# A change to a kernel

A Trainium2 kernel in raw Bass. Each change is traced through the code before it is run; then its result is given, and at the end why.

## The inputs

From the reference program:

~~~python
kernel_name = 'mk_conv_preact_d2_conv_nchw256_r2_5adcac'
_drawn_inputs = setup_inputs
def setup_inputs(seed: int=0):
    np.random.seed(seed)
    _w = jnp.asarray
    def _rec_inputs():
        import jax
        import jax.numpy as jnp
        _gk = jax.random.key(seed)
        x = -0.0003929 + 0.9999 * jax.random.normal(jax.random.fold_in(_gk, 1), (16, 128, 32, 32), jnp.float32)
        return x
    x = _rec_inputs()
    def _L0_conv_setup():
        import jax, jax.numpy as jnp
        import numpy as np
        from jax import lax
        BN_EPS = 1e-05
        key = jax.random.key(seed)
        ks = jax.random.split(key, 4)
        B, C1, H, W = (16, 128, 32, 32)
        E, C2, K = (4, 128, 3)
        x = jax.random.normal(ks[0], (B, C1, H, W), dtype=jnp.float32)
        w_route = jax.random.normal(ks[1], (E, C1), dtype=jnp.float32) * 0.02
        b_route = jnp.zeros((E,), dtype=jnp.float32)
        w_experts = jax.random.normal(ks[2], (E, C2, C1, K, K), dtype=jnp.float32) * 0.02
        bn_gamma = jnp.ones((C2,), dtype=jnp.float32)
        bn_beta = jnp.zeros((C2,), dtype=jnp.float32)
        bn_mean = jnp.zeros((C2,), dtype=jnp.float32)
        bn_var = jnp.ones((C2,), dtype=jnp.float32)
        return {'x': x, 'w_route': w_route, 'b_route': b_route, 'w_experts': w_experts, 'bn_gamma': bn_gamma, 'bn_beta': bn_beta, 'bn_mean': bn_mean, 'bn_var': bn_var}
    _L0_conv_all = _L0_conv_setup()
    _L0_conv_in = {k: v for k, v in _L0_conv_all.items() if k in ('w_route', 'b_route', 'w_experts', 'bn_gamma', 'bn_beta', 'bn_mean', 'bn_var')}
    del _L0_conv_all
    def _L1_conv_setup():
        import jax, jax.numpy as jnp
        import numpy as np
        key = jax.random.key(seed)
        kx, kw = jax.random.split(key)
        x = jax.random.normal(kx, (32, 128, 56, 56), dtype=jnp.float32)
        W = jax.random.normal(kw, (128, 128, 3, 3), dtype=jnp.float32)
        return {'x': x, 'W': W}
    _L1_conv_all = _L1_conv_setup()
    _L1_conv_in = {k: v for k, v in _L1_conv_all.items() if k in ('W',)}
    del _L1_conv_all
    return {'x': x, 'L0_conv_w_route': _L0_conv_in['w_route'], 'L0_conv_b_route': _L0_conv_in['b_route'], 'L0_conv_w_experts': _L0_conv_in['w_experts'], 'L0_conv_bn_gamma': _L0_conv_in['bn_gamma'], 'L0_conv_bn_beta': _L0_conv_in['bn_beta'], 'L0_conv_bn_mean': _L0_conv_in['bn_mean'], 'L0_conv_bn_var': _L0_conv_in['bn_var'], 'L1_conv_W': _L1_conv_in['W']}
def setup_inputs(seed=0):
    import zlib
    import numpy as np
    out = dict(_drawn_inputs(seed))
    spreads = {'L0_conv_b_route': (0.0, 0.381),
     'L0_conv_bn_gamma': (1.0, 0.2),
     'L0_conv_bn_beta': (0.0, 0.1),
     'L0_conv_bn_mean': (0.0, 0.1),
     'L0_conv_bn_var': (1.0, 0.2)}
    factors = {'L0_conv_w_route': 52.774}
    for name, (base, spread) in spreads.items():
        noise = np.random.default_rng([zlib.crc32(name.encode()), seed]).standard_normal(out[name].shape)
        drawn = base * np.exp(spread * noise) if base else spread * noise
        out[name] = jnp.asarray(drawn.astype(out[name].dtype))
    for name, factor in factors.items():
        out[name] = (out[name] * factor).astype(out[name].dtype)
    return out
~~~

## The kernel

This version passes the check below. Parts that the changes do not touch are left out, as marked.

~~~python
from contextlib import ExitStack
import numpy as np
import concourse.bass as bass
from concourse import mybir
F32 = mybir.dt.float32
F16 = mybir.dt.float16
I32 = mybir.dt.int32
ALU = mybir.AluOpType
ACT = mybir.ActivationFunctionType
B, C, H, W = 16, 128, 32, 32
E, K = 4, 3
HW = H * W
GSIZE = 4
PH = H + 2
KCO = K * C
BANK = 512
GN_EPS = 1e-5
BN_EPS = 1e-5
ACT_SCALE = 256.0
TILES, TROWS = H // 4, 4
POINTS = 6
M1, M2, P1, P2, P0, PINF = range(POINTS)
INVERSE_SCALE = -1.0 / 6.0
K_ZERO, K_INF = -1.5, -6.0
G0, G2, G1 = 0, 1, 2
KX_ORDER = (1, 0, 2)
DIRECT_PARTS = ((G1, (1,)), (G1, (0, 2)), (G0, (0, 1, 2)), (G2, (0, 1, 2)))
TAP_ORDER = (4, 3, 5, 1, 0, 2, 7, 6, 8)
MID, IN = 0, 1
LAG = 3
CHAINS = B + LAG
LATE = 1
LAST_TILES = 6
LAST_ROWS = LAST_TILES * TROWS
LAST_REST = H - LAST_ROWS + 1
LAST_SCALE = 64.0
RING = 3
QUARTERS = 4
WARM = (40, 8, 15, 16, 7)
FIRST_MIX = tuple((p, x) for p in range(4) for x in (1, 2, 3))
P_GAMMA, P_BETA, P_MEAN, P_VAR, P_WROUTE, P_BROUTE, P_COLS = 0, 1, 2, 3, 4, 8, 12
def build(nc, x, w_experts, w_sign, params, out):
# ... lines 43 to 47 left out
    with ExitStack() as ctx:
        def sb(name, shape, dt=F32):
            return ctx.enter_context(nc.sbuf_tensor(name, shape, dt))
        def psum(name, shape):
            return ctx.enter_context(nc.psum_tensor(name, shape, F32))
        def sem(name):
            return ctx.enter_context(nc.semaphore(name))
        X = sb("X", [C, B * HW])
        we = sb("we", [C, E, K, KCO])
        U = [sb(f"U{p}", [C, K, KCO]) for p in range(RING)]
        UM = [sb(f"UM{p}", [C, 4, KCO]) for p in range(2)]
# ... lines 59 to 62 left out
        V = [sb(f"V{p}", [C, TILES, POINTS, W]) for p in range(2)]
# ... lines 64 to 70 left out
        hi = [sb(f"hi{p}", [C, HW if p != (B - 1) % 2 else last_size], F16) for p in range(2)]
        lo = [sb(f"lo{p}", [C, HW if p != (B - 1) % 2 else last_size], F16) for p in range(2)]
        ev = [sb(f"ev{p}", [C, HW]) for p in range(2)]
        ws_raw = sb("ws_raw", [C, K * KCO])
        ws = sb("ws", [C, K * KCO], F16)
        wpoint = sb("wpoint", [C, 4, KCO], F16)
# ... lines 77 to 123 left out
        pb = psum("pb", [C, TILES, 2, W])
        pa = psum("pa", [C, TILES, 2, W])
        pe_ = psum("pe_", [C, TILES, 2, W])
        pc = psum("pc", [C, 2, BANK])
        pd = psum("pd", [C, 2, BANK])
# ... lines 129 to 186 left out
        y_ready = sem("y_ready")
        silu_ready = sem("silu_ready")
# ... lines 189 to 196 left out
        last_hi_ready = sem("last_hi_ready")
        last_lo_ready = sem("last_lo_ready")
        last_m_ready = sem("last_m_ready")
# ... lines 200 to 214 left out
        out_ready = sem("out_ready")
        stored = sem("stored")
        ND = 1
        DVE_RESIDUAL = (0, B - 1)
        def img(i):
            return X[:, i * HW:(i + 1) * HW]
        def quarter(q):
            n = HW // QUARTERS
            return img(0)[:, q * n:(q + 1) * n]
        def flat(ap):
            return ap.rearrange("p a b -> p (a b)")
        def flat3(ap):
            return ap.rearrange("p t k w -> p (t k w)")
        def wait(eng, s, n):
            if n > 0:
                eng.wait_ge(s, n)
        def rank(t):
            return max(t - ND, 0)
        def mixes_before(t):
            return len(DIRECT_PARTS) * (E - 1) * min(t, ND) + (E - 1) * rank(t)
        def firsts_before(t):
            return len(DIRECT_PARTS) * min(t, ND) + rank(t)
        def kernel_part(u, part):
            g, taps = DIRECT_PARTS[part]
            row = u[:, g, :].rearrange("p (k n) -> p k n", k=K)
            return row[:, taps[0]:taps[-1] + 1:max(taps[-1] - taps[0], 2) if len(taps) == 2 else 1, :]
        def direct_bank(i):
            return (pc, pd)[i + 2 - ND]
        def cols(c):
            return (IN if c < LAG else MID), (2 if c < B else 1)
        def small_bank(c):
            return pc[:, c - 1, :] if c in (1, 2) else ps[:]
        def in_one(c):
            return LAG <= c < CHAINS - 1
        def nm(c, k):
            return stats[:, c, k:k + 1]
        def spread(c, k):
            return stats[:, c, 3 - k:4 - k]
        def gstats(c, a, b, step=1):
            return small_bank(c)[:, 256 + 4 * c + a:256 + 4 * c + b:step]
        def gnm(c, k):
            return gstats(c, k, k + 1)
        def gvar(c, k):
            return gstats(c, 3 - k, 4 - k)
        def gnm_chain(c):
            return c + 1 if c < LAG else LAG + 1
        def logits(c):
            return flat3(pa[:])[:, 0:E] if c == 0 else small_bank(c)[:, 128 + E * c:128 + E * (c + 1)]
        def dma_added_before(i):
            return sum(1 for j in range(i % 2, i, 2) if j not in DVE_RESIDUAL)
        def h_before(i):
            return sum(1 for j in DVE_RESIDUAL if j < i)
        def wait_h(eng, i):
            if i == B - 1:
                eng.wait_ge(h_ready, h_before(i) + 2)
            elif i in DVE_RESIDUAL:
                eng.wait_ge(h_ready, h_before(i) + 1)
            else:
                eng.wait_ge(added[i % 2], 16 * (dma_added_before(i) + 1))
        def silus(i):
            return i + 1 + (i == B - 1)
        def his(i):
            return i + 2
        def plane(part, i):
            return part[i % 2][:, 0:HW].rearrange("p (h w) -> p h w", w=W)
        def last_points(part):
            n = LAST_TILES * POINTS * W
            return part[(B - 1) % 2][:, 0:n].rearrange("p (t k w) -> p t k w", k=POINTS, w=W)
        def last_rest(part):
            n = LAST_TILES * POINTS * W
            return part[(B - 1) % 2][:, n:n + LAST_REST * W].rearrange("p (h w) -> p h w", w=W)
        def columns_to(c):
            return sum(cols(k)[1] - cols(k)[0] for k in range(1, c + 1))
        def mixed_to(part, x):
            return FIRST_MIX.index((part, x)) + 1
        def reach(k, first, last, size):
            return max(first, 1 - k), min(last, size + 1 - k)
        block = ctx.enter_context(nc.Block())
        @block.sync
        def _(sp):
            def load(i):
                sp.dma_start(img(i), x_v[i, :, :]).then_inc(x_loaded[i], 16)
            def load_row(slot, row):
                sp.dma_start(we[:, :, slot, :], we_v[:, row, :, :]).then_inc(we_loaded[slot], 16)
            for q in (0, 2):
                sp.dma_start(quarter(q), x_quarters[0, q, :, :]).then_inc(x_quarter_loaded[q], 16)
            sp.dma_start(prm[:], params).then_inc(prm_loaded, 16)
            load(1)
            load_row(G1, 1)
            load_row(G0, 0)
            load_row(G2, 2)
            load(2)
            load(3)
            sp.dma_start(ws_raw[:], ws_v).then_inc(ws_loaded, 16)
            for i in range(4, B):
                sp.wait_ge(x_loaded[i - 3], 16)
                load(i)
            for i in range(B - LATE):
                wait_h(sp, i)
                sp.dma_start(out_v[i, :, :], img(i)).then_inc(h_stored[i], 16)
            sp.wait_ge(out_ready, 2)
            sp.dma_start(out_v[B - 1, :, 0:LAST_ROWS * W], img(B - 1)[:, 0:LAST_ROWS * W]).then_inc(stored, 16)
# ... lines 317 to 321 left out
        def _(pool):
            g = nc.gpsimd
            def power(c):
                a, b = cols(c)
                if c == 0:
                    pool.wait_ge(first_ve_ready, 1)
                else:
                    pool.wait_ge(ve_ready, c)
                g.tensor_tensor(rstd[:, c, a:b], ve[:, c, a:b], nhalf[:, a:b], ALU.pow).then_inc(rstd_ready, 1)
            def residual(i):
                pool.wait_ge(silu_ready, silus(i))
                g.dma_start(img(i), flat3(y[i % 2][:]), accum_op=ALU.add).then_inc(added[i % 2], 16)
            def add_output(i):
                pool.wait_ge(h_stored[i], 16)
                pool.wait_ge(evacuated, i + 1)
                g.dma_start(out_v[i, :, :], ev[i % 2][:], accum_op=ALU.add).then_inc(out_added[i % 2], 16)
            def add_output_half(i, half):
                part = slice(half * BANK, (half + 1) * BANK)
                pool.wait_ge(h_stored[i], 16)
                pool.wait_ge(evacuated, i + half + 1)
                g.dma_start(out_v[i, :, part], ev[i % 2][:, part], accum_op=ALU.add).then_inc(half_added[half], 16)
# ... lines 343 to 370 left out
        def _(pe):
            mm_ = nc.tensor.matmul
            def warm(products):
                for n in range(products):
                    mm_(pd[:, 0, 0:C], ones16[:], ones16[:], start=True, stop=True)
            def first_group_mean():
                pe.wait_ge(agg_ready, 1)
                mm_(gnm(0, IN), gneg[:], agg[0][:, 0:1], start=True, stop=True).then_inc(gnm_ready, 1)
            def wait_bank(c):
                if c > 2:
                    wait(pe, nbias_mid_ready, c - LAG)
                    pe.wait_ge(nbias_in_ready, min(c, B))
                    pe.wait_ge(dev_ready, min(c, B) - 1)
                    pe.wait_ge(th_ready, min(c, B))
            def group_mean(c):
                k = cols(c)[0]
                if k == IN:
                    pe.wait_ge(nm_in_ready, c + 1)
                else:
                    pe.wait_ge(nm_mid_ready, c - LAG + 1)
                wait_bank(c)
                mm_(gnm(c, k), gmat[:], nm(c, k), start=True, stop=True).then_inc(gnm_ready, 1)
            def group_var(c):
                k = cols(c)[0]
                if c == 0:
                    pe.wait_ge(first_spread_ready, 1)
                else:
                    pe.wait_ge(spread_ready, columns_to(c))
                data = first_spread_col[:] if c == 0 else spread(c, k)
                mm_(gvar(c, k), gmat[:], data, start=True, stop=True).then_inc(gvar_ready, 1)
            def group_stats(c):
                if c < B:
                    pe.wait_ge(nm_in_ready, c + 1)
                pe.wait_ge(nm_mid_ready, c - LAG + 1)
                pe.wait_ge(spread_ready, columns_to(c))
                wait_bank(c)
                step = 1 if c < B else 3
                mm_(gstats(c, 0, 4, step), gmat[:], stats[:, c, 0:4:step], start=True, stop=True).then_inc(gvar_ready, 1)
            def route_logits(i):
                pe.wait_ge(pooled_ready, i + 1)
                mm_(logits(i), ones[:], pooled[:, i, :], start=True, stop=True).then_inc(logits_ready, 1)
            def direct_part(i, part, half, some=slice(None)):
                slot, taps = DIRECT_PARTS[part]
# ... lines 414 to 428 left out
                if last and kx == taps[-1]:
                    mm.then_inc(direct_ready, 1)
            def point(t, bank, j, k, weights):
                for n, kx in enumerate(KX_ORDER):
                    c0, c1 = reach(kx, 0, W, W)
                    mm = mm_(bank[:, :, j, c0:c1], weights[:, kx * C:(kx + 1) * C],
                             V[t % 2][:, :, k, c0 + kx - 1:c1 + kx - 1], start=(n == 0), stop=(n == K - 1))
                return mm
            def minus_points(t):
                r = rank(t)
                pe.wait_ge(v_ready, 5 * r + 2)
                wait(pe, minus_ready, r)
                for j, k in enumerate((M1, M2)):
                    pe.wait_ge(kernel_ready, 4 * r + k + 1)
                    mm = point(t, pb, j, k, UM[t % 2][:, k, :])
                mm.then_inc(m_ready, 1)
            def plus_points(t):
                r = rank(t)
                pe.wait_ge(v_ready, 5 * r + 4)
                wait(pe, sums_ready, 2 * r)
                for j, k in enumerate((P1, P2)):
                    pe.wait_ge(kernel_ready, 4 * r + k + 1)
                    mm = point(t, pa, j, k, UM[t % 2][:, k, :])
                mm.then_inc(m_ready, 1)
            def end_points(t):
                r = rank(t)
                pe.wait_ge(v_ready, 5 * r + 5)
                wait(pe, y_ready, 4 * r)
                for j, (k, slot) in enumerate(((P0, G0), (PINF, G2))):
                    mm = point(t, pe_, j, k, U[t % RING][:, slot, :])
                mm.then_inc(m_ready, 1)
            def product(i, part, tap, first, last):
                ky, kx = tap // K, tap % K
                r0, r1 = reach(ky, first // W, last // W, H)
                c0, c1 = reach(kx, 0, W, W)
                rows = pc[:, first // BANK, 0:last - first].rearrange("p (h w) -> p h w", w=W)
                mm = mm_(rows[:, r0 - first // W:r1 - first // W, c0:c1], ws[:, tap * C:(tap + 1) * C],
                         plane((hi, lo)[part], i)[:, r0 + ky - 1:r1 + ky - 1, c0 + kx - 1:c1 + kx - 1],
                         start=(part == 0 and tap == TAP_ORDER[0]), stop=(part == 1 and tap == TAP_ORDER[-1]))
                if part == 1 and tap == TAP_ORDER[-1]:
                    mm.then_inc(conv_ready, 1)
            def sign_half(i, part, half, taps=TAP_ORDER):
                if part == 0:
                    pe.wait_ge(hi_ready, 1 if i == half == 0 else his(i))
                    if half == 0:
                        wait(pe, evacuated, min(i, B - LATE))
                else:
                    pe.wait_ge(lo_ready, i + 1)
                for tap in taps:
                    product(i, part, tap, half * BANK, (half + 1) * BANK)
            def last_pair(part, n):
                r = rank(B)
                bank, points = ((pb, (M1, M2)), (pa, (P1, P2)), (pe_, (P0, PINF)))[n]
                if part == 0:
                    pe.wait_ge(last_hi_ready, n + 1)
                    if n == 0:
                        pe.wait_ge(sign_points_ready, 4)
                        pe.wait_ge(minus_ready, r)
                    elif n == 1:
                        pe.wait_ge(sums_ready, 2 * r)
                    else:
                        pe.wait_ge(y_ready, 4 * r + 2)
                else:
                    pe.wait_ge(last_lo_ready, n + 1)
                for j, k in enumerate(points):
                    weights = ws[:, (k - P0) * 2 * KCO:((k - P0) * 2 + 1) * KCO] if k >= P0 else wpoint[:, k, :]
                    for m, kx in enumerate(KX_ORDER):
                        c0, c1 = reach(kx, 0, W, W)
                        mm = mm_(bank[:, 0:LAST_TILES, j, c0:c1], weights[:, kx * C:(kx + 1) * C],
                                 last_points((hi, lo)[part])[:, :, k, c0 + kx - 1:c1 + kx - 1],
                                 start=(part == j == m == 0), stop=(part == j == 1 and m == K - 1))
                if part == 1:
                    mm.then_inc(last_m_ready, 1)
            def last_residual():
                pe.wait_ge(silu_ready, 1)
                pe.wait_ge(eye_ready, 1)
                pe.wait_ge(h_ready, h_before(B - 1) + 2)
                mm_(pd[:, 0, 0:(H - LAST_ROWS) * W], eye[:], img(B - 1)[:, LAST_ROWS * W:HW], start=True, stop=False)
            def last_direct(part):
                (pe.wait_ge(last_hi_ready, 4) if part == 0 else pe.wait_ge(last_lo_ready, 4))
                rows = pd[:, 0, 0:(H - LAST_ROWS) * W].rearrange("p (h w) -> p h w", w=W)
                for tap in TAP_ORDER:
                    ky, kx = tap // K, tap % K
                    r0, r1 = reach(ky, LAST_ROWS, H, H)
                    c0, c1 = reach(kx, 0, W, W)
                    first = r0 + ky - 1 - (LAST_ROWS - 1)
                    mm = mm_(rows[:, r0 - LAST_ROWS:r1 - LAST_ROWS, c0:c1], ws[:, tap * C:(tap + 1) * C],
                             last_rest((hi, lo)[part])[:, first:first + r1 - r0, c0 + kx - 1:c1 + kx - 1],
                             start=False, stop=(part == 1 and tap == TAP_ORDER[-1]))
                if part == 1:
                    mm.then_inc(last_m_ready, 1)
            def sign_conv_last():
                i = B - 2
                last_pair(0, 0)
                sign_half(i, 1, 1, TAP_ORDER[4:6])
                last_pair(1, 0)
                last_pair(0, 1)
                last_pair(1, 1)
                sign_half(i, 1, 1, TAP_ORDER[6:])
                last_direct(0)
                last_direct(1)
                last_pair(0, 2)
                last_pair(1, 2)
            pe.wait_ge(zeroed, 2)
            warm(WARM[0])
            pe.wait_ge(zeroed, 3)
            pe.wait_ge(gmat_ready, 2)
            first_group_mean()
            warm(WARM[1])
            group_var(0)
            warm(WARM[2])
            route_logits(0)
            warm(WARM[3])
            group_mean(1)
            warm(WARM[4])
            direct_part(0, 0, 0)
            group_var(1)
            direct_part(0, 0, 1)
            direct_part(0, 1, 0)
            route_logits(1)
            direct_part(0, 1, 1)
            direct_part(0, 2, 0)
            group_mean(2)
            direct_part(0, 2, 1, slice(0, 2))
            group_var(2)
            direct_part(0, 2, 1, slice(2, 3))
            direct_part(0, 3, 0)
            direct_part(0, 3, 1)
            route_logits(2)
            for t in range(1, B + 1):
                c = t + LAG - 1
                if t < B:
                    minus_points(t)
# ... lines 562 to 569 left out
                if t == B:
                    sign_conv_last()
                elif t == B - 1:
                    sign_half(t - 1, 0, 0)
                    sign_half(t - 1, 0, 1, TAP_ORDER[:5])
# ... lines 575 to 589 left out
        def _(act):
            activation = nc.scalar.activation
            def mean_in(i):
                act.wait_ge(x_loaded[i], 16)
                wait(act, nm_in_ready, i)
                activation(junk["mean"][:], img(i), ACT.Identity, scale=-1.0 / HW,
                           accum_out=nm(i, IN)).then_inc(nm_in_ready, 1)
            def var_in(i):
                act.wait_ge(nm_in_ready, i + 1)
                wait(act, var_in_ready, i)
                activation(junk["var"][:], img(i), ACT.Square, bias=nm(i, IN),
                           accum_out=var[:, i, IN:IN + 1]).then_inc(var_in_ready, 1)
            def mean_mid(i):
                c = i + LAG
                act.wait_ge(silu_ready, silus(i))
                activation(nm(c, MID), ysum[:, i:i + 1], ACT.Identity, bias=nm(i, IN),
                           scale=-1.0 / HW).then_inc(nm_mid_ready, 1)
            def var_mid(i):
                c = i + LAG
                wait_h(act, i)
                act.wait_ge(nm_mid_ready, i + 1)
                wait(act, var_mid_ready, i)
                activation(junk["mid"][:], img(i), ACT.Square, bias=nm(c, MID),
                           accum_out=var[:, c, MID:MID + 1]).then_inc(var_mid_ready, 1)
            def last_mean():
                i, c = B - 1, CHAINS - 1
                act.wait_ge(silu_ready, silus(i) - 1)
                activation(last_nm[:], ysum[:, i:i + 1], ACT.Identity, bias=nm(i, IN),
                           scale=-1.0 / HW).then_inc(last_nm_ready, 1)
                act.wait_ge(silu_ready, silus(i))
                act.wait_ge(last_nm_ready, 1)
                activation(nm(c, MID), last_ysum[:], ACT.Identity, bias=last_nm[:, 0:1],
                           scale=-1.0 / HW).then_inc(nm_mid_ready, 1)
# ... lines 623 to 656 left out
            def add_variance(c, k):
                act.wait_ge(dev2_ready, c)
                if k == IN:
                    act.wait_ge(var_in_ready, c + 1)
                else:
                    act.wait_ge(var_mid_ready, c - LAG + 1)
                activation(spread(c, k), dev2[:, c, k:k + 1], ACT.Identity, bias=var[:, c, k:k + 1],
                           scale=float(HW)).then_inc(spread_ready, 1)
            def deviation(c):
                if c < B:
                    act.wait_ge(nm_in_ready, c + 1)
                    activation(dev[:, c:c + 1], gnm(c, IN), ACT.Identity, bias=nm(c, IN), scale=-1.0) \
                        .then_inc(dev_ready, 1)
            def deviations(c):
                squares(c)
                deviation(c)
                add_variance(c, IN)
            def variance(c):
                k = cols(c)[0]
                last = c == CHAINS - 1
                act.wait_ge(gvar_ready, c + 1)
                activation(ve[:, c, k:k + 1], gvar(c, k), ACT.Identity, bias=epsilon[:, last:last + 1],
                           scale=1.0 / (HW * (LAST_SCALE if last else ACT_SCALE) ** 2)).then_inc(ve_ready, 1)
# ... lines 680 to 691 left out
            def bias(c, k):
                act.wait_ge(rstd_ready, c + 1)
                activation(nbias[:, c, k:k + 1], gnm(c, k), ACT.Copy,
                           scale=rstd[:, c, k:k + 1]).then_inc((nbias_mid_ready, nbias_in_ready)[k], 1)
            def pooled_plane(i):
                act.wait_ge(dev_ready, i)
                act.wait_ge(rstd_ready, i + 1)
                activation(zr[:, i:i + 1], dev[:, i:i + 1], ACT.Copy, scale=rstd[:, i, IN:IN + 1]) \
                    .then_inc(zr_ready, 1)
            def normalise(i):
                if i - RING >= ND:
                    act.wait_ge(v_ready, 5 * (rank(i - RING) + 1))
                elif i - RING >= 0:
                    act.wait_ge(direct_ready, 2 * (i - RING + 1))
                normalise_rows(i, 0, H)
            def normalise_rows(i, first, last):
                act.wait_ge(nbias_in_ready, i + 1)
                activation(xn[i % RING][:, 1 + first:1 + last, :],
                           img(i).rearrange("p (h w) -> p h w", h=H)[:, first:last, :], ACT.Identity,
                           bias=nbias[:, i, IN:IN + 1], scale=rstd[:, i, IN:IN + 1]).then_inc(xn_ready, 1)
            def routing(i):
                act.wait_ge(logits_ready, i + 1)
                activation(th[:, i, :], logits(i), ACT.Tanh, scale=0.5).then_inc(th_ready, 1)
                act.wait_ge(th_ready, i + 1)
                activation(route[:, i, :], th[:, i, :], ACT.Copy, bias=0.5, scale=0.5).then_inc(route_ready, 1)
            def mix(i):
                act.wait_ge(route_ready, i + 1)
                if i - RING >= ND:
                    act.wait_ge(m_ready, 3 * (rank(i - RING) + 1))
                elif i - RING >= 0:
                    act.wait_ge(direct_ready, 2 * (i - RING + 1))
# ... lines 723 to 726 left out
            def mix_first_part(i, part):
                act.wait_ge(route_ready, i + 1)
                act.wait_ge(we_loaded[DIRECT_PARTS[part][0]], 16)
                activation(kernel_part(U[i % RING], part), kernel_part(we[:, 0, :, :], part), ACT.Copy,
                           scale=route[:, i, 0:1]).then_inc(mix_first, 1)
            def sign_weights():
                act.wait_ge(ws_loaded, 16)
                activation(ws[:], ws_raw[:], ACT.Sign).then_inc(ws_ready, 1)
            def copy_minus(t):
                r = rank(t)
                act.wait_ge(m_ready, 3 * r + 1)
                wait(act, sums_ready, 2 * r)
                activation(minus[:], flat3(pb[:]), ACT.Copy).then_inc(minus_ready, 1)
            def silu(i):
                if i == 0:
                    act.wait_ge(bn_ready, 5)
                if i < ND:
                    act.wait_ge(direct_ready, 2 * (i + 1))
                    activation(flat3(y[i % 2][:]), flat(direct_bank(i)[:]), ACT.Silu, bias=bn_shift[:, 0:1],
                               scale=bn_direct[:, 0:1], accum_out=ysum[:, i:i + 1]).then_inc(silu_ready, 1)
                elif i < B - 1:
                    act.wait_ge(y_ready, 4 * (rank(i) + 1))
                    activation(flat3(y[i % 2][:]), flat3(y[i % 2][:]), ACT.Silu, bias=bn_shift[:, 0:1],
                               scale=bn_tiles[:, 0:1], accum_out=ysum[:, i:i + 1]).then_inc(silu_ready, 1)
                else:
                    for half in range(2):
                        act.wait_ge(y_ready, 4 * rank(i) + 4 + 2 * half)
                        part = flat3(y[i % 2][:, half * (TILES // 2):(half + 1) * (TILES // 2), :, :])
                        activation(part, part, ACT.Silu, bias=bn_shift[:, 0:1], scale=bn_tiles[:, 0:1],
                                   accum_out=(ysum[:, i:i + 1], last_ysum[:])[half]).then_inc(silu_ready, 1)
            def split_hi(i):
                c = i + LAG
                act.wait_ge(nbias_mid_ready, i + 1)
                if i >= 2:
                    act.wait_ge(conv_ready, 2 * (i - 1))
                for first, last in ((0, H // 2 + 1), (H // 2 + 1, H)) if i == 0 else ((0, H),):
                    activation(plane(hi, i)[:, first:last, :], img(i).rearrange("p (h w) -> p h w", h=H)[:, first:last, :],
                               ACT.Identity, bias=nbias[:, c, MID:MID + 1], scale=rstd[:, c, MID:MID + 1]) \
                        .then_inc(hi_ready, 1)
            def split_hn(i):
                c = i + LAG
                wait(act, lo_ready, i)
                activation(hn[:], img(i), ACT.Identity, bias=nbias[:, c, MID:MID + 1],
                           scale=rstd[:, c, MID:MID + 1]).then_inc(hn_ready, 1)
            def last_hi():
# ... lines 772 to 774 left out
                for n, k in enumerate((M1, P1, P0)):
                    act.wait_ge(last_v_ready, (2, 4, 5)[n])
                    activation(last_points(hi)[:, :, k:k + 2, :], V[0][:, 0:LAST_TILES, k:k + 2, :], ACT.Copy,
                               scale=rstd[:, c, MID:MID + 1]).then_inc(last_hi_ready, 1)
                activation(last_rest(hi), xn[1][:, LAST_ROWS:H + 1, :], ACT.Copy,
                           scale=rstd[:, c, MID:MID + 1]).then_inc(last_hi_ready, 1)
            def last_copy_minus():
                act.wait_ge(last_m_ready, 1)
                act.wait_ge(sums_ready, 2 * rank(B))
                activation(minus[:, 0:LAST_TILES * 2 * W], flat3(pb[:])[:, 0:LAST_TILES * 2 * W],
                           ACT.Copy).then_inc(last_minus_ready, 1)
            def last_direct_out():
                act.wait_ge(last_m_ready, 3)
                activation(last_out, pd[:, 0, 0:(H - LAST_ROWS) * W], ACT.Copy,
                           scale=1.0 / LAST_SCALE).then_inc(last_out_ready, 1)
                act.wait_ge(last_out_ready, 1)
                act.dma_start(out_v[B - 1, :, LAST_ROWS * W:HW], last_out).then_inc(stored, 16)
            def evacuate(i):
                act.wait_ge(conv_ready, 2 * (i + 1))
                if i >= 2:
                    act.wait_ge(out_added[i % 2], 16 * (i // 2))
                activation(ev[i % 2][:], flat(pc[:]), ACT.Copy, scale=1.0 / ACT_SCALE).then_inc(evacuated, 1)
            def evacuate_half(i, half):
                act.wait_ge(conv_ready, 2 * i + half + 1)
                act.wait_ge(out_added[i % 2], 16 * (i // 2))
                activation(ev[i % 2][:, half * BANK:(half + 1) * BANK], pc[:, half, :], ACT.Copy,
                           scale=1.0 / ACT_SCALE).then_inc(evacuated, 1)
# ... lines 802 to 884 left out
        def _(dve):
            v = nc.vector
            def group_matrix():
                dve.wait_ge(gdist_ready, 1)
                v.tensor_scalar(gge[:], gdist[:], -float(GSIZE - 1), 1.0 / GSIZE, ALU.is_ge, ALU.mult) \
                 .then_inc(gge_ready, 1)
                dve.wait_ge(gge_ready, 1)
                v.scalar_tensor_tensor(out=gmat[:], in0=gdist[:], scalar=0.0, in1=gge[:], op0=ALU.is_le,
                                       op1=ALU.mult).then_inc(gmat_ready, 1)
                dve.wait_ge(gmat_ready, 1)
                v.tensor_scalar(gneg[:], gmat[:], -1.0, None, ALU.mult).then_inc(gmat_ready, 1)
            def parameters():
                dve.wait_ge(prm_loaded, 16)
                v.tensor_scalar(bn_ve[:], prm[:, P_VAR:P_VAR + 1], BN_EPS, None, ALU.add).then_inc(bn_ve_ready, 1)
                v.tensor_scalar(bshare[:], prm[:, P_BROUTE:P_BROUTE + E], 1.0 / C, None, ALU.mult) \
                 .then_inc(route_prm_ready, 1)
                v.tensor_scalar(wroute[:], prm[:, P_WROUTE:P_WROUTE + E], -1.0 / ACT_SCALE, None, ALU.mult) \
                 .then_inc(route_prm_ready, 1)
            def bn_factor():
                dve.wait_ge(bn_rs_ready, 1)
                v.tensor_tensor(bn_full[:], bn_rs[:], prm[:, P_GAMMA:P_GAMMA + 1], ALU.mult).then_inc(bn_ready, 1)
            def bn_scales():
                dve.wait_ge(bn_ready, 1)
                v.tensor_tensor(bn_mscale[:], bn_full[:], prm[:, P_MEAN:P_MEAN + 1], ALU.mult).then_inc(bn_ready, 1)
                v.tensor_scalar(bn_direct[:], bn_full[:], 1.0 / ACT_SCALE, None, ALU.mult).then_inc(bn_ready, 1)
                v.tensor_scalar(bn_tiles[:], bn_full[:], INVERSE_SCALE / ACT_SCALE, None, ALU.mult) \
                 .then_inc(bn_ready, 1)
            def bn_offset():
                dve.wait_ge(bn_ready, 2)
                v.tensor_tensor(bn_shift[:], prm[:, P_BETA:P_BETA + 1], bn_mscale[:], ALU.subtract) \
                 .then_inc(bn_ready, 1)
            def part_stats(i, n):
                size = HW // parts[i].shape[1]
                v.bn_stats(parts[i][:, n, :], img(i)[:, n * size:(n + 1) * size]).then_inc(parts_ready, 1)
            def aggregate(i):
                dve.wait_ge(parts_ready, QUARTERS + 2 * i)
                v.bn_aggr(agg[i][:], parts[i][:]).then_inc(agg_ready, 1)
            def columns(i):
                dve.wait_ge(agg_ready, i + 1)
                v.tensor_scalar(nm(i, IN), agg[i][:, 0:1], -1.0, None, ALU.mult).then_inc(nm_in_ready, 1)
                v.tensor_scalar(var[:, i, IN:IN + 1], agg[i][:, 1:2], float(HW), None, ALU.mult) \
                 .then_inc(var_in_ready, 1)
            def first_spread():
                dve.wait_ge(gnm_ready, 1)
                v.tensor_scalar(first_d[:], gnm(0, IN), agg[0][:, 0:1], None, ALU.add) \
                 .then_inc(first_d_ready, 1)
                dve.wait_ge(first_d_ready, 1)
                v.scalar_tensor_tensor(out=first_spread_col[:], in0=first_d[:], scalar=first_d[:, 0:1],
                                       in1=agg[0][:, 1:2], op0=ALU.mult, op1=ALU.add).then_inc(first_spread_ready, 1)
            def first_routes():
                dve.wait_ge(route_prm_ready, 2)
                v.tensor_scalar(first_dev[:], wroute[:], first_d[:, 0:1], -1.0, ALU.mult, ALU.mult) \
                 .then_inc(first_dev_ready, 1)
                v.tensor_scalar(base[:], agg[0][:, 0:1], first_d[:, 0:1], None, ALU.subtract).then_inc(base_ready, 1)
            def first_variance():
                dve.wait_ge(gvar_ready, 1)
                v.tensor_scalar(ve[:, 0, IN:IN + 1], gvar(0, IN), 1.0 / ACT_SCALE ** 2,
                                GN_EPS / ACT_SCALE ** 2, ALU.mult, ALU.add).then_inc(first_ve_ready, 1)
            def first_pooled():
                dve.wait_ge(first_dev_ready, 1)
                dve.wait_ge(rstd_ready, 1)
                v.scalar_tensor_tensor(out=pooled[:, 0, :], in0=first_dev[:], scalar=rstd[:, 0, IN:IN + 1],
                                       in1=bshare[:], op0=ALU.mult, op1=ALU.add).then_inc(pooled_ready, 1)
            def top_rows():
                dve.wait_ge(nbias_in_ready, 1)
                dve.wait_ge(zeroed, 4 + RING)
                last = H // 2 + 1
                v.tensor_scalar(xn[0][:, 1:1 + last, :], img(0).rearrange("p (h w) -> p h w", h=H)[:, 0:last, :],
                                rstd[:, 0, IN:IN + 1], nbias[:, 0, IN:IN + 1], ALU.mult, ALU.add) \
                 .then_inc(xn_top_ready, 1)
            def pool_routes(c):
                if c < B:
                    dve.wait_ge(zr_ready, c)
                    v.scalar_tensor_tensor(out=pooled[:, c, :], in0=wroute[:], scalar=zr[:, c:c + 1], in1=bshare[:],
                                           op0=ALU.mult, op1=ALU.add).then_inc(pooled_ready, 1)
            def mix_part(part, e):
                if e == 1:
                    dve.wait_ge(mix_first, part + 1)
                else:
                    dve.wait_ge(mixed, mixed_to(part, e - 1))
                u = kernel_part(U[0], part)
                v.scalar_tensor_tensor(out=u, in0=kernel_part(we[:, e, :, :], part), scalar=route[:, 0, e:e + 1],
                                       in1=u, op0=ALU.mult, op1=ALU.add).then_inc(mixed, 1)
            def mix(i, e):
                if i < ND or i >= B:
                    return
                if e == 1:
                    dve.wait_ge(mix_first, firsts_before(i) + 1)
                else:
                    dve.wait_ge(mixed, mixes_before(i) + e - 1)
                v.scalar_tensor_tensor(out=flat(U[i % RING][:]), in0=flat(we[:, e, :, :]), scalar=route[:, i, e:e + 1],
                                       in1=flat(U[i % RING][:]), op0=ALU.mult, op1=ALU.add).then_inc(mixed, 1)
            def even_rows(i):
                if i < ND or i >= B:
                    return
                u = U[i % RING]
                dve.wait_ge(mixed, mixes_before(i + 1))
                v.tensor_tensor(even[:, 0, :], u[:, G0, :], u[:, G2, :], ALU.add).then_inc(even_ready, 1)
                v.scalar_tensor_tensor(out=even[:, 1, :], in0=u[:, G2, :], scalar=4.0, in1=u[:, G0, :],
                                       op0=ALU.mult, op1=ALU.add).then_inc(even_ready, 1)
# ... lines 985 to 995 left out
            def all_rows(i):
                if i < ND or i >= B:
                    return
                dve.wait_ge(xn_ready, i + 1)
                v.scalar_tensor_tensor(out=flat3(e_rows[:]), in0=flat(xn[i % RING][:, 0:H, :]), scalar=-4.0,
                                       in1=flat(xn[i % RING][:, 2:2 + H, :]), op0=ALU.mult, op1=ALU.add) \
                 .then_inc(e_ready, 1)
            def inner_rows(i):
                if i < ND or i >= B:
                    return
                rows = lambda first: xn[i % RING][:, first:first + H, :].rearrange("p (t k) w -> p t (k w)", k=TROWS)
                v.tensor_tensor(f_rows[:].rearrange("p t k w -> p t (k w)"), rows(2)[:, :, W:3 * W],
                                rows(0)[:, :, W:3 * W], ALU.subtract).then_inc(f_ready, 1)
# ... lines 1009 to 1018 left out
            def transform_plus(i):
                if i < ND or i >= B:
                    return
                vi = V[i % 2]
                v.tensor_tensor(vi[:, :, P1, :], e_rows[:, :, 2, :], e_rows[:, :, 1, :], ALU.add) \
                 .then_inc(v_ready, 1)
                v.scalar_tensor_tensor(out=vi[:, :, P2, :], in0=f_rows[:, :, 0, :], scalar=2.0,
                                       in1=f_rows[:, :, 1, :], op0=ALU.mult, op1=ALU.add).then_inc(v_ready, 1)
            def transform_ends(i):
                if i < ND or i >= B:
                    return
                vi = V[i % 2]
                er = e_rows[:].rearrange("p t k w -> p t (k w)")
                v.tensor_tensor(vi[:].rearrange("p t k w -> p t (k w)")[:, :, P0 * W:(PINF + 1) * W],
                                er[:, :, 2 * W:4 * W], er[:, :, 0:2 * W], ALU.subtract).then_inc(v_ready, 1)
            def inverse_sums(t):
                r = rank(t)
                dve.wait_ge(minus_ready, r + 1)
                dve.wait_ge(m_ready, 3 * r + 2)
                v.tensor_tensor(flat3(sums[:]), flat3(pa[:]), minus[:], ALU.add).then_inc(sums_ready, 1)
                v.tensor_tensor(flat3(diffs[:]), flat3(pa[:]), minus[:], ALU.subtract).then_inc(sums_ready, 1)
            def inverse_inner(t):
                r, yt = rank(t), y[t % 2]
# ... lines 1042 to 1052 left out
                v.scalar_tensor_tensor(out=yt[:, :, 1, :], in0=diffs[:, :, 1, :], scalar=-0.5, in1=diffs[:, :, 0, :],
                                       op0=ALU.mult, op1=ALU.add).then_inc(y_ready, 1)
                v.tensor_tensor(yt[:, :, 2, :], sums[:, :, 0, :], sums[:, :, 1, :], ALU.subtract).then_inc(y_ready, 1)
            def inverse_outer(t):
                r, yt = rank(t), y[t % 2]
                dve.wait_ge(outer_ready, 2 * r + 2)
                dve.wait_ge(m_ready, 3 * r + 3)
                for a, b in ((0, TILES // 2), (TILES // 2, TILES)) if t == B - 1 else ((0, TILES),):
                    for k, row, scale in ((0, 0, K_ZERO), (1, 3, K_INF)):
                        v.scalar_tensor_tensor(out=yt[:, a:b, row, :], in0=pe_[:, a:b, k, :], scalar=scale,
                                               in1=outer[:, a:b, k, :], op0=ALU.mult, op1=ALU.add) \
                         .then_inc(y_ready, 1)
            def residual(i):
                dve.wait_ge(silu_ready, silus(i))
                v.tensor_tensor(img(i), flat3(y[i % 2][:]), img(i), ALU.add).then_inc(h_ready, 1)
            def residual_last():
                i = B - 1
                for half in range(2):
                    dve.wait_ge(silu_ready, silus(i) - 1 + half)
                    part = img(i)[:, half * BANK:(half + 1) * BANK]
                    rows = flat3(y[i % 2][:, half * (TILES // 2):(half + 1) * (TILES // 2), :, :])
                    v.tensor_tensor(part, rows, part, ALU.add).then_inc(h_ready, 1)
            def low_part(i):
                dve.wait_ge(hn_ready, i + 1)
                dve.wait_ge(hi_ready, his(i))
                if i >= 2:
                    dve.wait_ge(conv_ready, 2 * (i - 1))
                v.tensor_tensor(lo[i % 2][:, 0:HW], hn[:], hi[i % 2][:, 0:HW], ALU.subtract).then_inc(lo_ready, 1)
            def sign_points():
                dve.wait_ge(ws_ready, 1)
# ... lines 1083 to 1089 left out
                for k, op, scale in ((M1, ALU.subtract, -2.0), (P1, ALU.add, 2.0)):
                    v.tensor_tensor(wpoint[:, k, :], even_s[:, 0, :], g(1), op).then_inc(sign_points_ready, 1)
                    v.scalar_tensor_tensor(out=wpoint[:, k + 1, :], in0=g(1), scalar=scale, in1=even_s[:, 1, :],
                                           op0=ALU.mult, op1=ALU.add).then_inc(sign_points_ready, 1)
# ... lines 1094 to 1096 left out
            def centre_last():
                i, c = B - 1, CHAINS - 1
                dve.wait_ge(gnm_ready, gnm_chain(c))
                v.tensor_scalar(last_gm[:], gnm(c, MID), 1.0, None, ALU.mult).then_inc(last_gm_ready, 1)
                dve.wait_ge(last_gm_ready, 1)
                dve.wait_ge(h_ready, h_before(i) + 2)
                v.tensor_scalar(xn[1][:, 1:1 + H, :], img(i).rearrange("p (h w) -> p h w", h=H), last_gm[:, 0:1], None,
                                ALU.add).then_inc(centred, 1)
            def last_rows_of_points():
                dve.wait_ge(centred, 1)
                n = LAST_ROWS
                v.scalar_tensor_tensor(out=flat3(e_rows[:, 0:LAST_TILES]), in0=flat(xn[1][:, 0:n, :]), scalar=-4.0,
                                       in1=flat(xn[1][:, 2:2 + n, :]), op0=ALU.mult, op1=ALU.add) \
                 .then_inc(last_e_ready, 1)
                rows = lambda first: xn[1][:, first:first + n, :].rearrange("p (t k) w -> p t (k w)", k=TROWS)
                v.tensor_tensor(f_rows[:, 0:LAST_TILES].rearrange("p t k w -> p t (k w)"), rows(2)[:, :, W:3 * W],
                                rows(0)[:, :, W:3 * W], ALU.subtract).then_inc(last_f_ready, 1)
            def last_transform_pairs():
                er, fr, vi = e_rows[:, 0:LAST_TILES], f_rows[:, 0:LAST_TILES], V[0][:, 0:LAST_TILES]
                dve.wait_ge(last_e_ready, 1)
                dve.wait_ge(last_f_ready, 1)
                for k, op, scale in ((M1, ALU.subtract, -2.0), (P1, ALU.add, 2.0)):
                    v.tensor_tensor(vi[:, :, k, :], er[:, :, 2, :], er[:, :, 1, :], op).then_inc(last_v_ready, 1)
                    v.scalar_tensor_tensor(out=vi[:, :, k + 1, :], in0=fr[:, :, 0, :], scalar=scale,
                                           in1=fr[:, :, 1, :], op0=ALU.mult, op1=ALU.add).then_inc(last_v_ready, 1)
            def last_transform_ends():
                er, vi = e_rows[:, 0:LAST_TILES], V[0][:, 0:LAST_TILES]
                ew = er.rearrange("p t k w -> p t (k w)")
                v.tensor_tensor(vi.rearrange("p t k w -> p t (k w)")[:, :, P0 * W:(PINF + 1) * W],
                                ew[:, :, 2 * W:4 * W], ew[:, :, 0:2 * W], ALU.subtract).then_inc(last_v_ready, 1)
            def last_low_pair(n):
                c, k = CHAINS - 1, (M1, P1, P0)[n]
                dve.wait_ge(rstd_ready, c + 1)
                dve.wait_ge(sign_points_ready, 4)
                dve.wait_ge(last_hi_ready, n + 1)
                dve.wait_ge(last_v_ready, (2, 4, 5)[n])
                v.scalar_tensor_tensor(out=last_points(lo)[:, :, k:k + 2, :], in0=V[0][:, 0:LAST_TILES, k:k + 2, :],
                                       scalar=rstd[:, c, MID:MID + 1], in1=last_points(hi)[:, :, k:k + 2, :],
                                       op0=ALU.mult, op1=ALU.subtract).then_inc(last_lo_ready, 1)
            def last_low_rest():
                c = CHAINS - 1
                dve.wait_ge(last_hi_ready, 4)
                v.scalar_tensor_tensor(out=last_rest(lo), in0=xn[1][:, LAST_ROWS:H + 1, :],
                                       scalar=rstd[:, c, MID:MID + 1], in1=last_rest(hi), op0=ALU.mult,
                                       op1=ALU.subtract).then_inc(last_lo_ready, 1)
            def last_inverse():
                n, scale = LAST_TILES * 2 * W, INVERSE_SCALE / LAST_SCALE
                dve.wait_ge(last_minus_ready, 1)
                dve.wait_ge(last_m_ready, 2)
                v.tensor_tensor(flat3(sums[:])[:, 0:n], flat3(pa[:])[:, 0:n], minus[:, 0:n], ALU.add) \
                 .then_inc(last_sums_ready, 1)
                v.tensor_tensor(flat3(diffs[:])[:, 0:n], flat3(pa[:])[:, 0:n], minus[:, 0:n], ALU.subtract) \
                 .then_inc(last_sums_ready, 1)
                sm, df, yt = sums[:, 0:LAST_TILES], diffs[:, 0:LAST_TILES], y[0][:, 0:LAST_TILES]
                wait_h(dve, B - 2)
                dve.wait_ge(last_sums_ready, 1)
                v.tensor_tensor(yt[:, :, 2, :], sm[:, :, 0, :], sm[:, :, 1, :], ALU.subtract) \
                 .then_inc(last_rows_ready, 1)
                v.scalar_tensor_tensor(out=yt[:, :, 0, :], in0=sm[:, :, 1, :], scalar=-0.25, in1=sm[:, :, 0, :],
                                       op0=ALU.mult, op1=ALU.add).then_inc(last_rows_ready, 1)
                dve.wait_ge(last_sums_ready, 2)
                v.scalar_tensor_tensor(out=yt[:, :, 1, :], in0=df[:, :, 1, :], scalar=-0.5, in1=df[:, :, 0, :],
                                       op0=ALU.mult, op1=ALU.add).then_inc(last_rows_ready, 1)
                v.scalar_tensor_tensor(out=yt[:, :, 3, :], in0=df[:, :, 1, :], scalar=-2.0, in1=df[:, :, 0, :],
                                       op0=ALU.mult, op1=ALU.add).then_inc(last_rows_ready, 1)
                dve.wait_ge(last_rows_ready, 4)
                part = img(B - 1)[:, 0:LAST_ROWS * W]
                v.scalar_tensor_tensor(out=part, in0=flat3(yt), scalar=scale, in1=part, op0=ALU.mult, op1=ALU.add) \
                 .then_inc(inner_added, 1)
            def last_outputs():
                dve.wait_ge(inner_added, 1)
                dve.wait_ge(last_m_ready, 4)
                rows = img(B - 1).rearrange("p (t k w) -> p t k w", k=TROWS, w=W)
                for k, row, scale in ((0, 0, K_ZERO), (1, 3, K_INF)):
                    part = rows[:, 0:LAST_TILES, row, :]
                    v.scalar_tensor_tensor(out=part, in0=pe_[:, 0:LAST_TILES, k, :],
                                           scalar=scale * INVERSE_SCALE / LAST_SCALE, in1=part,
                                           op0=ALU.mult, op1=ALU.add).then_inc(out_ready, 1)
            group_matrix()
            for q in range(QUARTERS):
                dve.wait_ge(x_quarter_loaded[q], 16)
                part_stats(0, q)
            aggregate(0)
            parameters()
            columns(0)
            first_spread()
            first_routes()
            first_variance()
            dve.wait_ge(x_loaded[1], 16)
            part_stats(1, 0)
            first_pooled()
            part_stats(1, 1)
            top_rows()
            aggregate(1)
            columns(1)
            for part in range(2):
                for x in (1, 2, 3):
                    mix_part(part, x)
            mix_part(2, 1)
            pool_routes(1)
            mix_part(2, 2)
            mix_part(2, 3)
            bn_factor()
            bn_scales()
            all_rows(1)
            bn_offset()
# ... lines 1203 to 1251 left out
def kernel(x, L0_conv_w_route, L0_conv_b_route, L0_conv_w_experts, L0_conv_bn_gamma, L0_conv_bn_beta,
# ... lines 1253 to 1265 left out
    args = [nc.dram_tensor(n, a.shape, mybir.dt.from_np(a.dtype), kind="ExternalInput").ap() for n, a in arrays.items()]
    out = nc.dram_tensor("out", (B, C, H, W), F32, kind="ExternalOutput").ap()
# ... lines 1268 to 1271 left out
~~~

## The check

Each version is built for the chip and then run in the instruction-level simulator with its race detector on. The run must end, and the outputs must be finite and agree with the reference within bounds. A version can fail by a data race, a semaphore race, a deadlock, NaN or inf, wrong values, a read of memory that it has not written, or a refusal by the build. The simulator fills memory that was never written with NaN and refuses most reads of bytes that still belong to an earlier tile.

## Change 1, to the kernel above

~~~diff
--- before.py
+++ after.py
@@ -283,6 +283,9 @@
         def last_rest(part):
             n = LAST_TILES * POINTS * W
             return part[(B - 1) % 2][:, n:n + LAST_REST * W].rearrange("p (h w) -> p h w", w=W)
+        def last_end(j):
+            bank = flat3(pe_[:]) if j == 0 else pd[:, 1, :]
+            return bank[:, 0:LAST_TILES * W].rearrange("p (t w) -> p t w", w=W)
         def columns_to(c):
             return sum(cols(k)[1] - cols(k)[0] for k in range(1, c + 1))
         def mixed_to(part, x):
@@ -478,26 +481,39 @@
                     product(i, part, tap, half * BANK, (half + 1) * BANK)
             def last_pair(part, n):
                 r = rank(B)
-                bank, points = ((pb, (M1, M2)), (pa, (P1, P2)), (pe_, (P0, PINF)))[n]
+                bank, points = ((pb, (M1, M2)), (pa, (P1, P2)))[n]
                 if part == 0:
                     pe.wait_ge(last_hi_ready, n + 1)
                     if n == 0:
                         pe.wait_ge(sign_points_ready, 4)
                         pe.wait_ge(minus_ready, r)
-                    elif n == 1:
+                    else:
                         pe.wait_ge(sums_ready, 2 * r)
-                    else:
-                        pe.wait_ge(y_ready, 4 * r + 2)
                 else:
                     pe.wait_ge(last_lo_ready, n + 1)
                 for j, k in enumerate(points):
-                    weights = ws[:, (k - P0) * 2 * KCO:((k - P0) * 2 + 1) * KCO] if k >= P0 else wpoint[:, k, :]
                     for m, kx in enumerate(KX_ORDER):
                         c0, c1 = reach(kx, 0, W, W)
-                        mm = mm_(bank[:, 0:LAST_TILES, j, c0:c1], weights[:, kx * C:(kx + 1) * C],
+                        mm = mm_(bank[:, 0:LAST_TILES, j, c0:c1], wpoint[:, k, kx * C:(kx + 1) * C],
                                  last_points((hi, lo)[part])[:, :, k, c0 + kx - 1:c1 + kx - 1],
                                  start=(part == j == m == 0), stop=(part == j == 1 and m == K - 1))
                 if part == 1:
+                    mm.then_inc(last_m_ready, 1)
+            def last_ends():
+                r = rank(B)
+                pe.wait_ge(last_hi_ready, 3)
+                pe.wait_ge(y_ready, 4 * r + 2)
+                pe.wait_ge(silu_ready, 1)
+                for j, k in enumerate((P0, PINF)):
+                    weights = ws[:, j * 2 * KCO:(j * 2 + 1) * KCO]
+                    for part in range(2):
+                        if j == 0 and part == 1:
+                            pe.wait_ge(last_lo_ready, 3)
+                        for m, kx in enumerate(KX_ORDER):
+                            c0, c1 = reach(kx, 0, W, W)
+                            mm = mm_(last_end(j)[:, :, c0:c1], weights[:, kx * C:(kx + 1) * C],
+                                     last_points((hi, lo)[part])[:, :, k, c0 + kx - 1:c1 + kx - 1],
+                                     start=(part == m == 0), stop=(part == 1 and m == K - 1))
                     mm.then_inc(last_m_ready, 1)
             def last_residual():
                 pe.wait_ge(silu_ready, 1)
@@ -527,8 +543,7 @@
                 sign_half(i, 1, 1, TAP_ORDER[6:])
                 last_direct(0)
                 last_direct(1)
-                last_pair(0, 2)
-                last_pair(1, 2)
+                last_ends()
             pe.wait_ge(zeroed, 2)
             warm(WARM[0])
             pe.wait_ge(zeroed, 3)
@@ -1165,11 +1180,11 @@
                  .then_inc(inner_added, 1)
             def last_outputs():
                 dve.wait_ge(inner_added, 1)
-                dve.wait_ge(last_m_ready, 4)
                 rows = img(B - 1).rearrange("p (t k w) -> p t k w", k=TROWS, w=W)
                 for k, row, scale in ((0, 0, K_ZERO), (1, 3, K_INF)):
+                    dve.wait_ge(last_m_ready, 4 + k)
                     part = rows[:, 0:LAST_TILES, row, :]
-                    v.scalar_tensor_tensor(out=part, in0=pe_[:, 0:LAST_TILES, k, :],
+                    v.scalar_tensor_tensor(out=part, in0=last_end(k),
                                            scalar=scale * INVERSE_SCALE / LAST_SCALE, in1=part,
                                            op0=ALU.mult, op1=ALU.add).then_inc(out_ready, 1)
             group_matrix()
~~~

### Trace

1. The diff, hunk by hunk.
 - Hunk 1 adds `last_end(j)`. For j = 0 it is the first 192 fp32 columns of `pe_`, for j = 1 the first 192 of `pd[:, 1, :]`; both are viewed as [C, 6, 32].
 - Hunk 2 narrows `last_pair` to n = 0, 1, on `pb` and `pa`. It adds `last_ends`, with waits on `last_hi_ready`, `y_ready`, `silu_ready` and `last_lo_ready`, matmuls into both views, and one `last_m_ready` increment per j.
 - Hunk 3 replaces `last_pair(0, 2)` and `last_pair(1, 2)` by `last_ends()`.
 - Hunk 4 makes `last_outputs` wait for `last_m_ready` 4 and then 5, and read `last_end(k)`.

2. Hunk 1, shapes. `pe_` is [C, 8, 2, 32], and `flat3` gives 512 columns. `LAST_TILES * W` is 6·32 = 192, and `"p (t w) -> p t w"` with w = 32 gives [C, 6, 32]. `pd` is [C, 2, 512], so `pd[:, 1, :]` is [C, 512] and the same view follows. Each view lies in 768 bytes of one 2 KiB bank. The closures name `pe_` and `pd`, defined in `build` ahead of the call; the engine parameter `pe` is another name. Nothing is out of bounds here.

3. Hunk 2, `last_pair`. For n = 0 the points are (0, 1) and for n = 1 (2, 3). All are below P0 = 4, so the old expression always chose `wpoint[:, k, :]`; the new `wpoint[:, k, kx * C:(kx + 1) * C]` is the same slice. Is the `else` for n = 1 still the `sums_ready` wait, 2·15 = 30? Yes, and the `y_ready` wait of the removed branch appears in `last_ends`. The increment stays under `if part == 1:`, so pair 0 gives `last_m_ready` 1 and pair 1 gives 2.

4. `last_ends`, operands. With k = 4 and j = 0, weights are `ws[:, 0:KCO]`; with k = 5 and j = 1, `ws[:, 2 * KCO:3 * KCO]`. The old formula `(k - P0) * 2 * KCO` gives the same slices. The moving operand `last_points((hi, lo)[part])[:, :, k, ...]` is 6 by at most 32 columns, 192 at most. Loop over `KX_ORDER` = (1, 0, 2): kx = 1 reaches columns 0 to 32 with source 0 to 32; kx = 0 reaches 1 to 32 with source 0 to 31; kx = 2 reaches 0 to 31 with source 1 to 32. Source and destination widths agree. Every operand is fp16 from SBUF and the output is fp32 PSUM, which is legal.

5. Accumulation flags. For j = 0, `start=(part == m == 0)` is true on the first product, kx = 1, which covers all 192 columns. The remaining five products add, because their bits are set. For j = 1 the first product starts again. Does that second start wipe group 0? The Trainium skill's PSUM page says that a starting matmul clears bits over its own 2 KiB bank only. Group 0 is in `pe_`, group 1 in `pd` bank 1, and group 0 has ended by then. Closed.
 The group in `pd` bank 0 begins in `last_residual` with `start=True` and continues in `last_direct` with `start=False`. It lies in another bank and is complete before `last_ends` on the queue, so it is untouched.

6. Operands written before use. `last_hi` increments `last_hi_ready` in the order M1, P1, P0, and its P0 trip writes `k:k + 2`, both P0 and PINF, so value 3 covers both hi points. On the lo side, `last_low_pair(2)` writes `k:k + 2` from k = 4. PE has already passed `last_direct(1)`, which waits `last_lo_ready` 4. Four increments exist (three pairs and the rest), so all lo data is complete whatever their order; the added wait for 3 cannot stick. j = 1 omits the lo wait, but j = 0 has already made it on the same queue. `ws` is written by `sign_weights`, and earlier sign products in the PE program consumed it.

7. Is `pe_` free when j = 0 writes? Its last reader is `inverse_outer(15)`. Counting `y_ready`: each transformed image before the last gives 4, so 14·4 = 56. Image 15 adds two from the inner rows (taken from the 4 per image; part of `inverse_inner` is left out) and four from the halved outer loop, total 62. `pe.wait_ge(y_ready, 4 * r + 2)` with r = 15 waits for 62. It closes the write-after-read, and 62 is reachable.

8. Is `pd` bank 1 free when j = 1 writes? Uses of `pd`: `warm` writes bank 0 at the start; `direct_bank(0)` is `(pc, pd)[1]`, that is `pd`, for image 0 only as ND = 1; `silu(0)` reads `flat(direct_bank(0)[:])`, both banks. `small_bank` uses `pc` or `ps`, and `logits(0)` uses `pa`. `direct_part` is partly left out, but its bank is the image-0 direct bank. The first `silu_ready` increment comes from `silu(0)`, since the later silus depend on `y_ready` and are calls for later images; `pe.wait_ge(silu_ready, 1)` orders the read before the new write. The earlier PE writes there precede on PE, whose matmuls complete in program order by the skill's TensorE page.

9. New concurrent access: ACT in `last_direct_out` waits `last_m_ready` 3 and reads `pd[:, 0, 0:256]` while PE writes `pd[:, 1, 0:192]`. Can this collide? `pd` occupies two banks of 512 fp32, and the skill's PSUM page reports accesses to different banks as clean. The bytes are disjoint too.
 The other pairing is DVE reading `pe_` after 4 while PE is on j = 1: `pe_` against `pd` bank 1, again separate banks.

10. Increment counts. `mm.then_inc(last_m_ready, 1)` in `last_ends` stands inside the j loop and outside the part loop, so it attaches to the part 1, kx = 2 product. Sequence: 1 for pair 0, 2 for pair 1, 3 for `last_direct(1)`, 4 for j = 0, 5 for j = 1. All five come from PE matmuls in order, so no wait can be met by a different increment. The waits of 1, 2 and 3 elsewhere keep their meaning, because the sequence up to 3 is unaltered.

11. Hunk 4. At k = 0, `dve.wait_ge(last_m_ready, 4)` precedes the read of `last_end(0)`, the complete P0 group. At k = 1 the wait for 5 precedes `last_end(1)`, PINF. The scales K_ZERO for row 0 and K_INF for row 3 still pair with P0 and PINF. `part` is [C, 6, 32], matching in0. There is one PSUM input and one SBUF input, which VectorE allows. `inner_added` 1 still precedes the read-modify-write of image 15. The two outputs touch rows 0 and 3, disjoint. `out_ready` still reaches 2, and SP stores after it.

12. Deadlock: does j = 0 or j = 1 need anything from `last_outputs` or `last_direct_out`? Its waits are `last_hi_ready` 3, `y_ready` 62, `silu_ready` 1 and `last_lo_ready` 3, none of which those increment. DVE in `last_outputs` waits only on PE progress, and `inner_added` depends on pairs 0 and 1. No cycle is introduced. The call lists in lines 802 to 884 and 1203 to 1251 are left out, but the new waits need nothing from a later place in them than the old ones did.

13. Weighing: no fault was found. The riskiest new access is the write to `pd` bank 1, closed against the only earlier reader by `pe.wait_ge(silu_ready, 1)` and kept apart from `last_direct_out` by the bank boundary. The remaining doubt is a hidden use of that bank in left-out lines. The forecast is that the version passes.

Verdict before the run: it passes the check (chance of passing: 94 in 100).

### Result

The version passed the check. It also gave the right result on a Trainium2 chip.

## Why change 1 passed

A near version failed with a data race:

~~~text
PsumBankConflict: PSUM bank conflict (core 0): DVE READ(pe_) and the earlier PE WRITE(pe_) both use PSUM bank 2, partitions 0-31, and nothing orders them: the earlier instruction is PE instruction #1008 and engine DVE is only synchronized with PE instructions through #1002.
Prior Instruction I-1654 :  PE Matmult out=[dt.float32@pe__set+32:[[512, 128], [64, 6], [1, 31]]] in=[dt.float16@lo1_set+161:[[1440, 128], [192, 6], [1, 31]], dt.float16@ws_set+1024:[[1152, 128], [1, 128]]] start_tensor_calc=False stop_tensor_calc=True tile_size=(128, 128) tile_position=(0, 0)  update:S[last_m_ready]++1
[cut]
~~~

From that version to this one:

~~~diff
--- before.py
+++ after.py
@@ -284,4 +284,7 @@
             n = LAST_TILES * POINTS * W
             return part[(B - 1) % 2][:, n:n + LAST_REST * W].rearrange("p (h w) -> p h w", w=W)
+        def last_end(j):
+            bank = flat3(pe_[:]) if j == 0 else pd[:, 1, :]
+            return bank[:, 0:LAST_TILES * W].rearrange("p (t w) -> p t w", w=W)
         def columns_to(c):
             return sum(cols(k)[1] - cols(k)[0] for k in range(1, c + 1))
@@ -501,4 +504,5 @@
                 pe.wait_ge(last_hi_ready, 3)
                 pe.wait_ge(y_ready, 4 * r + 2)
+                pe.wait_ge(silu_ready, 1)
                 for j, k in enumerate((P0, PINF)):
                     weights = ws[:, j * 2 * KCO:(j * 2 + 1) * KCO]
@@ -508,5 +512,5 @@
                         for m, kx in enumerate(KX_ORDER):
                             c0, c1 = reach(kx, 0, W, W)
-                            mm = mm_(pe_[:, 0:LAST_TILES, j, c0:c1], weights[:, kx * C:(kx + 1) * C],
+                            mm = mm_(last_end(j)[:, :, c0:c1], weights[:, kx * C:(kx + 1) * C],
                                      last_points((hi, lo)[part])[:, :, k, c0 + kx - 1:c1 + kx - 1],
                                      start=(part == m == 0), stop=(part == 1 and m == K - 1))
@@ -1181,5 +1185,5 @@
                     dve.wait_ge(last_m_ready, 4 + k)
                     part = rows[:, 0:LAST_TILES, row, :]
-                    v.scalar_tensor_tensor(out=part, in0=pe_[:, 0:LAST_TILES, k, :],
+                    v.scalar_tensor_tensor(out=part, in0=last_end(k),
                                            scalar=scale * INVERSE_SCALE / LAST_SCALE, in1=part,
                                            op0=ALU.mult, op1=ALU.add).then_inc(out_ready, 1)
~~~

The change splits the two end points so that DVE may read the P0 result after `last_m_ready` 4 while PE still computes PINF. That overlap is where it could most easily break. The line that keeps it right is `bank = flat3(pe_[:]) if j == 0 else pd[:, 1, :]`: P0 lies in `pe_`, PINF in the second bank of `pd`.

The near version kept both points in `pe_`, writing `pe_[:, 0:LAST_TILES, j, c0:c1]` and reading `pe_[:, 0:LAST_TILES, k, :]`, with the same wait `4 + k`. Its message names a DVE read and an earlier PE write of `pe_`, both in PSUM bank 2, with DVE synchronized only through PE #1002 against #1008. The six instructions #1003 to #1008 are one j's two parts times three `kx`. The printed write starts at element 32, the j = 1 columns, so the reader is likely the k = 0 read.

The rule stands in the PSUM page and the message: two engines may not use one bank and quadrant unordered, even at disjoint columns; different banks run clean.

Moving PINF brings a new hazard with `silu(0)`, which reads both banks of `pd`; `pe.wait_ge(silu_ready, 1)` orders that read first.

The trace in hindsight. The forecast was right. Step 9 decided it: DVE on `pe_` against PE on `pd` bank 1, and ACT on `pd` bank 0, are separate banks. Step 8 closes the reuse of `pd`.

The count in step 7 holds: images 1 to 14 give 56, then two inner and four outer give 62. The inner increments rest partly on left-out lines of `inverse_inner`.

Step 8 rests partly on left-out `direct_part`. The result settles the doubt in step 13 about a hidden use of `pd` bank 1.

To carry over. When a completion signal is split so that one engine reads the first PSUM result while PE computes the second, check that the two results lie in different banks, and that earlier readers of the newly used bank are waited for.
